# A change to a kernel

A Trainium2 kernel in raw Bass. Each change is traced through the code before it is run; then its result is given, and at the end why.

## The inputs

From the reference program:

~~~python
kernel_name = 'mk_adj_preln_d2_adj_r2_81eb5b'
_drawn_inputs = setup_inputs
def setup_inputs(seed: int=0):
    np.random.seed(seed)
    _w = jnp.asarray
    def _rec_inputs():
        import jax
        import jax.numpy as jnp
        _gk = jax.random.key(seed)
        x = -0.0005207 + 1.001 * jax.random.normal(jax.random.fold_in(_gk, 1), (8192, 128), jnp.float32)
        _w = (1.0 + jnp.arange(8192, dtype=jnp.float32)) ** (-0.5)
        _w = _w / _w.mean()
        _pij = jnp.clip(0.000488281 * _w[:, None] * _w[None, :], 0.0, 1.0)
        _a = jax.random.uniform(jax.random.fold_in(_gk, 2), (8192, 8192)) < _pij
        adj = _a.astype(jnp.int32)
        return (x, adj)
    x, adj = _rec_inputs()
    def _L0_gnn_setup():
        import jax, jax.numpy as jnp
        import numpy as np
        N = 4096
        D_IN = 128
        D_OUT = 128
        NEG_INF = -9000000000000000.0
        key = jax.random.key(seed)
        k1, k2, k3, k4 = jax.random.split(key, 4)
        node_features = jax.random.normal(k1, (N, D_IN), dtype=jnp.float32)
        adjacency_matrix = jax.random.randint(k2, (N, N), 0, 2, dtype=jnp.int32)
        W = jax.random.normal(k3, (D_OUT, D_IN), dtype=jnp.float32) / np.sqrt(D_IN)
        b_W = jnp.zeros((D_OUT,), dtype=jnp.float32)
        a_vec = jax.random.normal(k4, (2 * D_OUT,), dtype=jnp.float32) / np.sqrt(2 * D_OUT)
        b_a = jnp.zeros((1,), dtype=jnp.float32)
        return {'node_features': node_features, 'adjacency_matrix': adjacency_matrix, 'W': W, 'b_W': b_W, 'a_vec': a_vec, 'b_a': b_a}
    _L0_gnn_all = _L0_gnn_setup()
    _L0_gnn_in = {k: v for k, v in _L0_gnn_all.items() if k in ('W', 'b_W', 'a_vec', 'b_a')}
    del _L0_gnn_all
    def _L1_gnn_setup():
        import jax, jax.numpy as jnp
        import numpy as np
        N, F_IN, F_OUT = (4096, 128, 128)
        ALPHA = 0.2
        NEG = -9000000000000000.0
        key = jax.random.key(seed)
        k1, k2, k3, k4, k5 = jax.random.split(key, 5)
        h = jax.random.normal(k1, (N, F_IN), dtype=jnp.float32)
        adj = jax.random.randint(k2, (N, N), 0, 2, dtype=jnp.int32)
        W_w = jax.random.normal(k3, (F_IN, F_OUT), dtype=jnp.float32) / np.sqrt(F_IN)
        W_b = jax.random.normal(k4, (F_OUT,), dtype=jnp.float32) * 0.01
        a = jax.random.normal(k5, (2 * F_OUT, 1), dtype=jnp.float32) / np.sqrt(2 * F_OUT)
        return {'h': h, 'adj': adj, 'W_w': W_w, 'W_b': W_b, 'a': a}
    _L1_gnn_all = _L1_gnn_setup()
    _L1_gnn_in = {k: v for k, v in _L1_gnn_all.items() if k in ('W_w', 'W_b', 'a')}
    del _L1_gnn_all
    return {'x': x, 'adj': adj, 'L0_gnn_W': _L0_gnn_in['W'], 'L0_gnn_b_W': _L0_gnn_in['b_W'], 'L0_gnn_a_vec': _L0_gnn_in['a_vec'], 'L0_gnn_b_a': _L0_gnn_in['b_a'], 'L1_gnn_W_w': _L1_gnn_in['W_w'], 'L1_gnn_W_b': _L1_gnn_in['W_b'], 'L1_gnn_a': _L1_gnn_in['a']}
def setup_inputs(seed=0):
    import zlib
    import numpy as np
    out = dict(_drawn_inputs(seed))
    spreads = {'L0_gnn_b_W': (0.0, 0.1)}
    factors = {'L1_gnn_W_b': 6.954}
    for name, (base, spread) in spreads.items():
        noise = np.random.default_rng([zlib.crc32(name.encode()), seed]).standard_normal(out[name].shape)
        drawn = base * np.exp(spread * noise) if base else spread * noise
        out[name] = jnp.asarray(drawn.astype(out[name].dtype))
    for name, factor in factors.items():
        out[name] = (out[name] * factor).astype(out[name].dtype)
    return out
~~~

## The kernel

This version passes the check below. Parts that the changes do not touch are left out, as marked.

~~~python
import concourse.bass as bass
from concourse import mybir
from contextlib import ExitStack
import math
NODES = 8192
DIM = 128
LAYERS = 2
EPS = 1e-5
TILE = 128
TILES = NODES // TILE
ONE, POS_T, NEG_S = DIM, DIM + 1, DIM + 2
EXT = DIM + 3
# ... lines 13 to 18 left out
WORDS = NODES // PLANES
BANK = 512
QUARTERS = 4
QCOLS = NODES // QUARTERS
# ... lines 23 to 33 left out
X_GROUPS = TILES // X_GROUP
NODE_ROUNDS = 7
class EdgeList:
    def __init__(self, ident, tile, part, parts, cap, groups, chunks, base):
# ... lines 38 to 43 stand in the diff
        parts = 8 if t == 0 else 2 if t < 4 else 1
        cap = 48 if t == 0 else 32 if t < 8 else 24 if t < 20 else 16
        groups = 0 if t == 0 else 16 if t < 8 else 8
        mean = EDGES_PER_ROW * NODES * (math.sqrt(t + 1) - math.sqrt(t)) / math.sqrt(TILES) / parts
        chunks = math.ceil((mean + MARGIN * math.sqrt(mean)) / TILE)
        for part in range(parts):
            lists.append(EdgeList(len(lists), t, part, parts, cap, groups, chunks, base))
# ... lines 51 to 56 stand in the diff
MAX_PICKS = max(e.cap * e.chunks for e in LISTS)
class Unit:
    def __init__(self, tile, lists, first, last):
        self.tile, self.lists, self.first, self.last = tile, lists, first, last
def plan_rounds():
    heavy, light = list(range(12)), list(range(12, TILES))
    order = light[-10:]
    rest = light[:-10]
    for i in range(12):
        order += [heavy[i]] + rest[3 * i:3 * i + 3]
    order += rest[36:]
    extract = {}
    for k, t in enumerate(order):
        if t:
            extract.setdefault(k + 1, []).extend(OF_TILE[t])
        else:
            for v, e in enumerate(OF_TILE[0]):
                extract.setdefault(k + 3 + 4 * v, []).append(e)
    n = 0
    for k in sorted(extract):
        extract[k].sort(key=lambda e: e.tile == 0)
        for e in extract[k]:
            e.order, e.round = n, k
            n += 1
    units = []
    for t in range(TILES):
        if t == 0:
            units += [Unit(0, [e], i == 0, i == len(OF_TILE[0]) - 1) for i, e in enumerate(OF_TILE[0])]
        else:
            units.append(Unit(t, OF_TILE[t], True, True))
    waiting = sorted(units, key=lambda u: u.lists[-1].order)
    sums, k, budget = {}, NODE_ROUNDS + 1, 0
# ... lines 89 to 95 stand in the diff
                break
            if k < TILES and budget < min(size, 14):
                break
            budget -= size
            lists += len(u.lists)
            sums.setdefault(k, []).append(waiting.pop(0))
        k += 1
    return order, extract, units, sums, k
ORDER, EXTRACT, UNITS, SUMS, ROUNDS = plan_rounds()
TURN_0 = ORDER.index(0)
SUM_ORDER = [[u for k in range(ROUNDS) for u in SUMS.get(k, [])], UNITS]
FIRST_UNIT = [0, len(UNITS)]
U_OF = [{id(u): n for n, u in enumerate(us)} for us in SUM_ORDER]
FINISHED = [[u.tile for u in us if u.last] for us in SUM_ORDER]
F_OF = [{t: n for n, t in enumerate(ts)} for ts in FINISHED]
G_OF = []
for _us in SUM_ORDER:
    _n = len(G_OF) * len(LISTS)
    G_OF.append({e.id: _n + i for i, e in enumerate(e for u in _us for e in u.lists)})
GATHERED, SUMMED, _done, _slots = [{}, {}], [{}, {}], 0, [0] * LIST_SLOTS
for _l, _us in enumerate(SUM_ORDER):
    for _u in _us:
        for _e in _u.lists:
            _done += _e.chunks
            _slots[G_OF[_l][_e.id] % LIST_SLOTS] += _e.chunks
            SUMMED[_l][_e.id] = _done
            GATHERED[_l][_e.id] = _slots[G_OF[_l][_e.id] % LIST_SLOTS]
IN_ORDER = [[e for u in us for e in u.lists] for us in SUM_ORDER]
BY_G = IN_ORDER[0] + IN_ORDER[1]
KEPT = [sum(not e.groups and e.order <= n for e in LISTS) for n in range(len(LISTS))]
PARTIAL_OF = [{id(u): sum(not (v.first and v.last) for v in SUM_ORDER[l][:n]) + l * len(OF_TILE[0])
               for n, u in enumerate(SUM_ORDER[l])} for l in range(LAYERS)]
NODES_OF_ROUND = [list(range(TILES * k // NODE_ROUNDS, TILES * (k + 1) // NODE_ROUNDS)) for k in range(NODE_ROUNDS)]
def gat_kernel(nc, x, adj, w_0, b_w_0, a_vec_0, b_a_0, w_1, b_w_1, a_1, out):
    F32, F16, BF16, I32, FP8 = mybir.dt.float32, mybir.dt.float16, mybir.dt.bfloat16, mybir.dt.int32, mybir.dt.float8e4
    ALU, ACT, AX = mybir.AluOpType, mybir.ActivationFunctionType, mybir.AxisListType
    ds = bass.ds
    table = [nc.dram_tensor(f"node_table_{l}", (NODES, TABLE), F32, kind="Internal").ap() for l in range(LAYERS)]
    st_dram = [nc.dram_tensor(f"t_and_neg_s_{l}", (2, NODES), F32, kind="Internal").ap() for l in range(LAYERS)]
    x1_dram = nc.dram_tensor("x_after_layer_0", (NODES, DIM), F32, kind="Internal").ap()
    with ExitStack() as ctx:
        def sb(name, shape, dt):
            return ctx.enter_context(nc.sbuf_tensor(name, shape, dt))
# ... lines 139 to 142 left out
        adj_sb = sb("adj_sb", [128, ADJ_SLOTS, HCOLS], I32)
        sign_bytes, gathered_bytes = 2 * NODES, LIST_SLOTS * MAX_CHUNKS * TABLE * 4
        work = sb("work", [128, sign_bytes + gathered_bytes], FP8)
        sign = work[:, 0:sign_bytes].rearrange("p (s c) -> p s c", s=2)
        gathered = work[:, sign_bytes:sign_bytes + gathered_bytes].bitcast(F32).rearrange("p (s c d) -> p s c d", s=LIST_SLOTS, d=TABLE)
        member = sb("member", [128, CHUNKS * TILE], FP8)
# ... lines 149 to 152 left out
        found = sb("found", [128, 2, MAX_CAP], F32)
        found_i = sb("found_i", [128, 2, MAX_CAP], I32)
        word_i = sb("word_i", [128, 2, MAX_CAP], I32)
        bits = sb("bits", [128, 2, MAX_CAP * PLANES], I32)
        column = sb("column", [128, 2, MAX_CAP * PLANES], F32)
# ... lines 158 to 164 stand in the diff
        rank = sb("rank", [128, 2, MAX_CHUNKS], F32)
        at_rank = sb("at_rank", [128, 2, MAX_PICKS], F32)
        chosen_sum = sb("chosen_sum", [128, 2, MAX_CHUNKS], F32)
        source = sb("source", [128, CHUNKS], I32)
        row_of = sb("row_of", [128, CHUNKS], F32)
        degree = sb("degree", [128, len(LISTS)], F32)
        tile_degree = sb("tile_degree", [128, 2, 1], F32)
        true_degree = sb("true_degree", [128, QUARTERS * TILES], F32)
        overfull = sb("overfull", [128, len(LISTS)], F32)
# ... lines 174 to 196 left out
        ident_h = sb("ident_h", [128, PLANES, 128], F16)
        averager = sb("averager", [128, 128], F32)
        minus_half = sb("minus_half", [128, 1], F32)
        before = sb("before", [128, 2, 128], F32)
        count_h = sb("count_h", [128, MAX_CHUNKS * TILE], F16)
        word_part = sb("word_part", [128, WORDS], F16)
        bit_word = sb("bit_word", [128, PLANES], I32)
        plane_col = sb("plane_col", [128, PLANES], F32)
        count_s = sb("count_s", [128, MAX_CAP], F32)
# ... lines 206 to 220 left out
        degrees = sb("degrees", [128, 2], F32)
# ... lines 222 to 224 left out
        use_general = sb("use_general", [128, 1], I32)
# ... lines 226 to 234 left out
        cast_done, pack_done, words_kept = sem("cast_done"), sem("pack_done"), sem("words_kept")
        tops_done, degree_known, offset_ready, split_ready, member_ready, list_turned, list_ready = \
            sem("tops_done"), sem("degree_known"), sem("offset_ready"), sem("split_ready"), sem("member_ready"), \
            sem("list_turned"), sem("list_ready")
# ... lines 239 to 245 left out
        s_spread, z_done, leaky_done, prob_done, lone_done, weighted, chunk_summed = \
            sem("s_spread"), sem("z_done"), sem("leaky_done"), sem("prob_done"), sem("lone_done"), sem("weighted"), sem("chunk_summed")
# ... lines 248 to 255 left out
        units_in = [SUMS, {k: [u] for k, u in enumerate(UNITS)}]
        def tiles_of(units):
            return [u.tile for u in units if u.last]
        def lists_of(units):
            return [e for u in units for e in u.lists]
        def finish_index(l, t):
            return TILES * l + F_OF[l][t]
        def node_index(l, t):
            return t if l == 0 else TILES + F_OF[0][t]
# ... lines 265 to 274 left out
        def store_x_new(eng, l, t):
            n = finish_index(l, t)
            eng.wait_ge(x_done, n + 1)
            eng.dma_start(x_dst[l][t * TILE:(t + 1) * TILE, :], x_new[:, n % 4, :]).then_inc(x_stored[n % 4], 16)
# ... lines 279 to 288 left out
        def _(sp):
# ... lines 290 to 300 left out
            for k, t in enumerate(ORDER):
                for h in range(HALVES):
                    n = HALVES * k + h
                    if n >= ADJ_SLOTS:
                        sp.wait_ge(cast_done, QUARTERS // HALVES * (n - ADJ_SLOTS + 1))
# ... lines 306 to 316 left out
        def _(pool):
# ... lines 318 to 357 left out
            def node_sums(l, t):
# ... lines 359 to 365 left out
                else:
                    pool.wait_ge(summed_h, m)
                    pool.tensor_tensor(h_sum[:], h_sum[:], ext[:, m % EXT_SLOTS, 0:DIM], ALU.add).then_inc(summed_h, 1)
                pool.tensor_copy(nat_v[:, :, t:t + 1], ext[:, m % EXT_SLOTS, POS_T:NEG_S + 1].rearrange("p (c o) -> p c o", o=1)) \
                    .then_inc(st_kept, 1)
            def gather(l, e):
                g = G_OF[l][e.id]
                pool.wait_ge(list_ready, e.order + 1)
                if g >= LIST_SLOTS:
                    pool.wait_ge(chunk_summed, SUMMED[(g - LIST_SLOTS) // len(LISTS)][BY_G[g - LIST_SLOTS].id])
# ... lines 376 to 400 left out
        def _(pe):
# ... lines 402 to 413 left out
            def pack(k, q):
                pe.wait_ge(cast_done, QUARTERS * k + q + 1)
                if q == 0:
                    if k:
                        before_it = ORDER[k - 1]
                        if before_it:
                            pe.wait_ge(tops_done, max(e.order for e in OF_TILE[before_it]) + 1 - KEPT[max(e.order for e in OF_TILE[before_it])])
# ... lines 421 to 425 left out
                for b in range(PLANES // QUARTERS * q, PLANES // QUARTERS * (q + 1)):
                    for h in range(2):
                        first = WORDS * b + BANK * h
                        mm = pe.matmul(packed[:, BANK * h:BANK * (h + 1)], ident_h[:, b, :], sign[:, k % 2, first:first + BANK],
                                       start=False, stop=(b == PLANES - 1), skip_group_check=True)
                mm.then_inc(pack_done, 1)
            def offsets(e):
                pe.wait_ge(degree_known, e.order + 1)
                if e.order:
                    pe.wait_ge(list_ready, e.order)
                pe.matmul(ps_list[:, 0:1], before[:, 0, :], degree[:, e.id:e.id + 1], start=True, stop=True)
                pe.matmul(ps_list[:, 1:2], before[:, 1, :], degree[:, e.id:e.id + 1], start=True, stop=True).then_inc(offset_ready, 1)
            def turn_list(e):
                pe.wait_ge(split_ready, e.order + 1)
                pe.wait_ge(member_ready, e.order + 1)
                width, p = SEL_C + e.cap, e.order % 2
# ... lines 442 to 447 left out
                mm.then_inc(list_turned, 1)
            def spread_s(l, units):
                lists = lists_of(units)
                if not lists:
                    return
                first = G_OF[l][lists[0].id]
                pe.wait_ge(s_ready, l + 1)
                if first:
                    pe.wait_ge(z_done, first)
                for e in lists:
                    g = G_OF[l][e.id]
                    for c in range(e.chunks):
                        col = MAX_CHUNKS * (g % LIST_SLOTS) + c
                        for part in range(3):
                            mm = pe.matmul(ps_s[:, col:col + 1], member[:, TILE * (e.base + c):TILE * (e.base + c + 1)],
                                           s_parts[:, e.tile, part:part + 1], start=(part == 0), stop=(part == 2), skip_group_check=True)
                    mm.then_inc(s_spread, 1)
            def wait_bank(n):
                l = n // len(UNITS)
                u = SUM_ORDER[l][n % len(UNITS)]
                if u.first and u.last:
                    pe.wait_ge(x_done, finish_index(l, u.tile) + 1)
                else:
                    pe.wait_ge(part_done, PARTIAL_OF[l][id(u)] + 1)
            def sum_unit(l, u):
                n = FIRST_UNIT[l] + U_OF[l][id(u)]
                if n >= 2:
                    wait_bank(n - 2)
                to = acc[n % 2][:, 0:DIM + 1]
                if u.last:
                    pe.wait_ge(lone_done, finish_index(l, u.tile) + 1)
                    pe.wait_ge(mean_kept, l + 1)
                    pe.matmul(to, lone[:, finish_index(l, u.tile) % 2, :], mean_row[:], start=True, stop=False, skip_group_check=True)
                for e in u.lists:
                    g = G_OF[l][e.id]
                    pe.wait_ge(rows_gathered[g % LIST_SLOTS], 16 * GATHERED[l][e.id])
                    for c in range(e.chunks):
                        w = SUMMED[l][e.id] - e.chunks + c
                        pe.wait_ge(weighted, w + 1)
                        pe.matmul(to, weights[:, w % WEIGHT_SLOTS, :], gathered[:, g % LIST_SLOTS, c, 0:DIM + 1],
                                  start=(not u.last and e is u.lists[0] and c == 0), stop=(e is u.lists[-1] and c == e.chunks - 1),
                                  skip_group_check=True).then_inc(chunk_summed, 1)
# ... lines 490 to 505 left out
            for k in range(ROUNDS + 1):
                units, fresh = SUMS.get(k, []), [node_index(1, t) for t in tiles_of(SUMS.get(k - 1, []))]
                lists = EXTRACT.get(k, [])
                if k < NODE_ROUNDS:
# ... lines 510 to 512 left out
                    for q in range(QUARTERS):
                        for m in ms[len(ms) * q // QUARTERS:len(ms) * (q + 1) // QUARTERS]:
# ... lines 515 to 518 left out
                    for e in lists:
                        offsets(e)
                        turn_list(e)
                    continue
                if k == NODE_ROUNDS:
# ... lines 524 to 541 stand in the diff
                        turn(m)
# ... lines 543 to 548 stand in the diff
            close_nodes(1)
            pe.wait_ge(broken_known, 1)
            pe.wait_ge(mean_kept, 2)
            pe.matmul(ps_t[:, 0:n_flags], averager[:], broken[:], start=True, stop=True).then_inc(broken_counted, 1)
            spread_s(1, UNITS[:1])
            for i, u in enumerate(UNITS):
                spread_s(1, UNITS[i + 1:i + 2])
                sum_unit(1, u)
        @block.scalar
        def _(act):
            def cast(k, q):
                n = HALVES * k + q // 2
                act.wait_ge(adj_loaded[n % ADJ_SLOTS], 16 * (n // ADJ_SLOTS + 1))
                if k >= 2:
                    act.wait_ge(pack_done, QUARTERS * (k - 2) + q + 1)
                t, part = ORDER[k], q % 2
                nc.scalar.activation(sign[:, k % 2, QCOLS * q:QCOLS * (q + 1)], adj_sb[:, n % ADJ_SLOTS, QCOLS * part:QCOLS * (part + 1)],
                                     ACT.Relu, saturate=False, accum_out=true_degree[:, QUARTERS * t + q:QUARTERS * t + q + 1]).then_inc(cast_done, 1)
            def keep_words():
                act.wait_ge(pack_done, QUARTERS * (TURN_0 + 1))
                nc.scalar.copy(words_0[:], packed[:]).then_inc(words_kept, 1)
            def copy_turned(m):
                act.wait_ge(turned, m + 1)
                if m >= 2:
                    act.wait_ge(projected, m - 1)
                nc.scalar.copy(centred_t[:, m % 2, :], ps_t[:, 0:DIM]).then_inc(copied, 1)
# ... lines 575 to 578 left out
            def exp(l, e):
                g = G_OF[l][e.id]
                act.wait_ge(leaky_done, g + 1)
                if g >= LIST_SLOTS:
                    act.wait_ge(weighted, SUMMED[(g - LIST_SLOTS) // len(LISTS)][BY_G[g - LIST_SLOTS].id])
                nc.scalar.activation(prob[:, g % LIST_SLOTS, 0:e.chunks], leaky[:, g % LIST_SLOTS, 0:e.chunks], ACT.Exp).then_inc(prob_done, 1)
            def node_0(m):
                if m == 0:
                    copy_turned(0)
                if m + 1 < TILES:
                    copy_turned(m + 1)
                    if (m + 1) % X_GROUP == X_GROUP - 1 and (m + 1) // X_GROUP + X_SLOTS < X_GROUPS:
# ... lines 591 to 596 stand in the diff
                    ms = NODES_OF_ROUND[k]
# ... lines 598 to 627 stand in the diff
                exp(1, e)
        @block.vector
        def _(dve):
            steps = [0]
            def step(ins):
                steps[0] += 1
                ins.then_inc(dve_steps, 1)
                return steps[0]
            def settle(n=None):
                dve.wait_ge(dve_steps, steps[0] if n is None else n)
# ... lines 638 to 651 left out
            def node_centre(m):
# ... lines 653 to 659 left out
                nc.vector.tensor_scalar(var_eps[:, m % 2, :], mean_var[:, m % 2, 1:2], EPS, None, ALU.add).then_inc(var_done, 1)
            def node_ext(m):
# ... lines 662 to 667 left out
                nc.vector.scalar_tensor_tensor(out=ext[:, m % EXT_SLOTS, :], in0=ps_h[:, 0:EXT], scalar=rstd[:, m % 2, 0:1],
                                               in1=bias[m // TILES][:], op0=ALU.mult, op1=ALU.add).then_inc(ext_done, 1)
# ... lines 670 to 677 left out
            for l in range(LAYERS):
# ... lines 679 to 683 left out
                step(nc.vector.tensor_scalar(b_wide[l][:], ident[:], 0.0, b_raw[l][:, 0:1], ALU.mult, ALU.add))
            settle()
# ... lines 686 to 695 left out
            settle()
            for l in range(LAYERS):
                step(nc.vector.tensor_scalar(bias[l][:, ONE:ONE + 1], bias[l][:, ONE:ONE + 1], 1.0, None, ALU.add))
            nc.vector.tensor_tensor(bias[0][:, NEG_S:NEG_S + 1], bias[0][:, NEG_S:NEG_S + 1], b_a_sb[:], ALU.subtract) \
                .then_inc(setup_dve, 1)
            settle()
            dve.wait_ge(setup_dve, LAYERS + 1)
            dve.wait_ge(constants, N_CONST)
            def group_tops(e):
                if not e.groups:
                    return
                dve.wait_ge(pack_done, QUARTERS * (ORDER.index(e.tile) + 1))
                if e.order >= 2:
                    dve.wait_ge(list_ready, e.order - 1)
                stride = e.groups * e.parts
                for i in range(e.groups):
                    first = e.parts * i + e.part
                    ins = nc.vector.max(out=slots[:, e.order % 2, 8 * i:8 * (i + 1)], in_=packed[:, first:WORDS:stride])
                    if i == e.groups - 1:
                        ins.then_inc(tops_done, 1)
                    else:
                        step(ins)
            def largest_of(out, start, other, rounds):
                at = start
                for r in range(rounds):
                    best = step(nc.vector.max(out=out[:, 8 * r:8 * (r + 1)], in_=at))
                    if r < rounds - 1:
# ... lines 723 to 725 left out
                        settle()
                        at = to
            def word_tops(e):
                p = e.order % 2
                if e.groups:
                    dve.wait_ge(tops_done, e.order + 1 - KEPT[e.order])
                    settle()
                    n = 8 * e.groups
                    largest_of(found[:, p, 0:e.cap], slots[:, p, 0:n], [slots_b[:, p, 0:n], slots[:, p, 0:n]], e.cap // 8)
                else:
                    dve.wait_ge(words_kept, 1)
                    if e.order >= 2:
                        dve.wait_ge(list_ready, e.order - 1)
                    n = WORDS // e.parts
                    largest_of(found[:, p, 0:e.cap], words_0[:, e.part:WORDS:e.parts], [slots_b[:, p, 0:n], slots[:, p, 0:n]], e.cap // 8)
            def read_words(e):
                p = e.order % 2
                settle()
                step(nc.vector.tensor_scalar(found_i[:, p, 0:e.cap], found[:, p, 0:e.cap], float(WORDS), None, ALU.mult))
            def read_word(e):
                p = e.order % 2
                settle()
                step(nc.vector.tensor_scalar(word_i[:, p, 0:e.cap], found_i[:, p, 0:e.cap], WORDS - 1, None, ALU.bitwise_and))
            def wide(tile, e):
                return tile[:, e.order % 2, 0:e.cap * PLANES].rearrange("p (s b) -> p s b", b=PLANES)
            def read_bits(e):
                p, shape = e.order % 2, [128, e.cap, PLANES]
                step(nc.vector.tensor_tensor(wide(bits, e), found_i[:, p, 0:e.cap].unsqueeze(2).to_broadcast(shape),
                                             bit_word[:].unsqueeze(1).to_broadcast(shape), ALU.bitwise_and))
            def read_columns(e):
                p, shape = e.order % 2, [128, e.cap, PLANES]
                settle(steps[0] - 1)
                step(nc.vector.tensor_tensor(wide(column, e), word_i[:, p, 0:e.cap].unsqueeze(2).to_broadcast(shape),
                                             plane_col[:].unsqueeze(1).to_broadcast(shape), ALU.add))
            def edge_keys(e):
                p, n = e.order % 2, e.cap * PLANES
                settle()
                step(nc.vector.scalar_tensor_tensor(out=keys[:, p, 0:n], in0=bits[:, p, 0:n], scalar=0.0, in1=column[:, p, 0:n],
                                                    op0=ALU.not_equal, op1=ALU.mult))
            def edge_tops(e):
# ... lines 766 to 777 stand in the diff
                return step(nc.vector.tensor_copy(row_list[:, p, 0:2], ps_list[:, 0:2]))
            def spread_rows(e):
                p, n, width = e.order % 2, e.chunks * TILE, 2 + e.cap
                kept = keep_offsets(e)
                dve.wait_ge(dve_steps, kept)
                high = step(nc.vector.tensor_copy(list_hi[:, p, OFF_C:OFF_C + width], row_list[:, p, 0:width]))
                begin = step(nc.vector.tensor_scalar(begun[:, p, 0:n], count_h[:, 0:n], row_list[:, p, 0:1], None, ALU.is_ge, saturate=False))
                dve.wait_ge(dve_steps, high)
                nc.vector.tensor_tensor(list_lo[:, p, OFF_C:OFF_C + width], row_list[:, p, 0:width], list_hi[:, p, OFF_C:OFF_C + width],
                                        ALU.subtract).then_inc(split_ready, 1)
                dve.wait_ge(dve_steps, begin)
                nc.vector.scalar_tensor_tensor(out=member[:, TILE * e.base:TILE * e.base + n], in0=count_h[:, 0:n],
                                               scalar=row_list[:, p, 1:2], in1=begun[:, p, 0:n], op0=ALU.is_lt, op1=ALU.mult, saturate=False) \
                    .then_inc(member_ready, 1)
                step(nc.vector.tensor_scalar(overfull[:, e.id:e.id + 1], row_list[:, p, 1:2], float(-n), None, ALU.add))
            def choose_sources(e):
                p, c, width = e.order % 2, e.chunks, SEL_C + e.cap
                lists = ps_list[:, 0:width * c].rearrange("p (c w) -> p c w", w=width)
                shape = [128, c, e.cap]
                flat = at_rank[:, p, 0:c * e.cap].rearrange("p (c s) -> p c s", s=e.cap)
                dve.wait_ge(list_turned, e.order + 1)
                step(nc.vector.tensor_tensor(rank[:, p, 0:c], place[:, 0:c], lists[:, :, OFF_C:OFF_C + 1].rearrange("p c o -> p (c o)"),
                                             ALU.subtract))
                step(nc.vector.tensor_copy(row_of[:, e.base:e.base + c], lists[:, :, ROW_C:ROW_C + 1].rearrange("p c o -> p (c o)")))
                settle(steps[0] - 1)
                step(nc.vector.tensor_tensor(flat, count_s[:, 0:e.cap].unsqueeze(1).to_broadcast(shape),
                                             rank[:, p, 0:c].unsqueeze(2).to_broadcast(shape), ALU.is_equal))
                settle()
                step(nc.vector.tensor_tensor(flat, flat, lists[:, :, SEL_C:width], ALU.mult))
                settle()
                step(nc.vector.tensor_reduce(chosen_sum[:, p, 0:c], flat, AX.X, ALU.add))
                settle()
                nc.vector.tensor_scalar(source[:, e.base:e.base + c], chosen_sum[:, p, 0:c], -1.0, 0.0, ALU.add, ALU.max) \
                    .then_inc(list_ready, 1)
            def add_s_and_t(l, e):
                g = G_OF[l][e.id]
                slot = g % LIST_SLOTS
                dve.wait_ge(rows_gathered[slot], 16 * GATHERED[l][e.id])
                if g >= LIST_SLOTS:
                    dve.wait_ge(leaky_done, g - LIST_SLOTS + 1)
                nc.vector.tensor_tensor(z[:, slot, 0:e.chunks], ps_s[:, MAX_CHUNKS * slot:MAX_CHUNKS * slot + e.chunks],
                                        gathered[:, slot, 0:e.chunks, POS_T:POS_T + 1].rearrange("p c o -> p (c o)"), ALU.add) \
                    .then_inc(z_done, 1)
            def leak(l, e):
                g = G_OF[l][e.id]
                slot = g % LIST_SLOTS
                dve.wait_ge(z_done, g + 1)
                if g >= LIST_SLOTS:
                    dve.wait_ge(prob_done, g - LIST_SLOTS + 1)
                nc.vector.scalar_tensor_tensor(out=leaky[:, slot, 0:e.chunks], in0=z[:, slot, 0:e.chunks], scalar=LEAK,
                                               in1=z[:, slot, 0:e.chunks], op0=ALU.mult, op1=ALU.max).then_inc(leaky_done, 1)
            def mark_lone(l, u):
# ... lines 830 to 832 left out
                ids = [e.id for e in OF_TILE[u.tile]]
                of_tile = degree[:, ids[0]:ids[0] + 1]
                dve.wait_ge(degree_known, max(e.order for e in OF_TILE[u.tile]) + 1)
                if len(ids) > 1:
                    step(nc.vector.tensor_reduce(tile_degree[:, n % 2, :], degree[:, ids[0]:ids[-1] + 1], AX.X, ALU.add))
                    settle()
# ... lines 839 to 841 left out
                nc.vector.tensor_scalar(lone[:, n % 2, :], ident[:], of_tile, None, ALU.is_gt).then_inc(lone_done, 1)
            def weigh(l, e):
                g = G_OF[l][e.id]
                slot = g % LIST_SLOTS
                dve.wait_ge(prob_done, g + 1)
                dve.wait_ge(list_ready, e.order + 1)
                for c in range(e.chunks):
                    w = SUMMED[l][e.id] - e.chunks + c
                    if w >= WEIGHT_SLOTS:
                        dve.wait_ge(chunk_summed, w - WEIGHT_SLOTS + 1)
                    nc.vector.tensor_scalar(weights[:, w % WEIGHT_SLOTS, :], row_name[:], row_of[:, e.base + c:e.base + c + 1],
                                            prob[:, slot, c:c + 1], ALU.is_equal, ALU.mult).then_inc(weighted, 1)
            def add_part(l, u):
                n = FIRST_UNIT[l] + U_OF[l][id(u)]
                of = u.lists[-1]
                dve.wait_ge(chunk_summed, SUMMED[l][of.id])
                if u.first and u.last:
                    return
                here = acc[n % 2][:, 0:DIM + 1]
                if u.first:
                    nc.vector.tensor_copy(part_sum[:, 0, :], here).then_inc(part_done, 1)
                else:
                    dve.wait_ge(part_done, PARTIAL_OF[l][id(u)])
                    i = OF_TILE[0].index(of)
                    nc.vector.tensor_tensor(part_sum[:, i % 2, :], part_sum[:, 1 - i % 2, :], here, ALU.add).then_inc(part_done, 1)
            def whole(l, u):
                if u.first:
                    n = FIRST_UNIT[l] + U_OF[l][id(u)]
                    return acc[n % 2]
                return part_sum[:, (len(OF_TILE[u.tile]) - 1) % 2, :]
            def invert(l, u):
# ... lines 873 to 876 left out
                if not u.first:
                    dve.wait_ge(part_done, PARTIAL_OF[l][id(u)] + 1)
                nc.vector.reciprocal(rden[:, n % 2, :], whole(l, u)[:, DIM:DIM + 1]).then_inc(rden_done, 1)
            def finish(l, u):
# ... lines 881 to 888 left out
                ins = nc.vector.scalar_tensor_tensor(out=x_new[:, n % 4, :], in0=whole(l, u)[:, 0:DIM], scalar=rden[:, n % 2, :],
                                                     in1=x_old[:, n % 4, :], op0=ALU.mult, op1=ALU.add)
                ins.then_inc(x_done, 1)
            def keep_largest(l, k, values):
                step(nc.vector.tensor_reduce(largest[:, n_limits * l + k:n_limits * l + k + 1], values, AX.X, ALU.max,
                                             apply_absolute_value=True))
            def open_layer(l):
                dve.wait_ge(st_kept, TILES * (l + 1))
                t_all, neg_s = nat[:, 0:TILES], nat[:, TILES:2 * TILES]
                if l:
                    dve.wait_ge(s_spread, len(LISTS))
# ... lines 900 to 911 left out
                settle()
                nc.vector.tensor_copy(s_parts[:, :, 2], s_left[:, 1, :]).then_inc(s_ready, 1)
                dve.wait_ge(mean_ready, l + 1)
                nc.vector.tensor_copy(mean_row[:, 0:DIM], ps_t[:, 0:DIM]).then_inc(mean_kept, 1)
            def mark_broken():
# ... lines 917 to 923 stand in the diff
                settle()
                step(nc.vector.tensor_tensor(broken[:, 0:LAYERS * n_limits], largest[:], limit_row[:], ALU.is_gt))
                step(nc.vector.tensor_tensor(broken[:, n_flags - 2:n_flags - 1], degrees[:, 0:1], degrees[:, 1:2], ALU.not_equal))
                step(nc.vector.tensor_scalar(broken[:, n_flags - 1:n_flags], fullest[:], 0.0, None, ALU.is_gt))
                settle()
                dve.engine_nop().then_inc(broken_known, 1)
            def choose_path():
                dve.wait_ge(broken_counted, 1)
# ... lines 932 to 938 stand in the diff
                read_bits(e)
                read_columns(e)
# ... lines 941 to 948 stand in the diff
                if k < NODE_ROUNDS:
                    for e in lists:
                        group_tops(e)
# ... lines 952 to 957 left out
                    for e in lists:
                        rest_of(e)
                    continue
# ... lines 961 to 970 stand in the diff
                    word_tops(e)
                for m in fresh:
                    node_stats(m)
                for e in head:
                    read_words(e)
                for m in fresh:
                    node_mean(m)
                for e in head:
                    read_word(e)
                for m in fresh:
                    node_centre(m)
# ... lines 982 to 1005 stand in the diff
                    rest_of(e)
            open_layer(1)
            mark_broken()
            choose_path()
            def scores(u):
                dve.wait_ge(s_spread, G_OF[1][u.lists[-1].id] + 1)
                for e in u.lists:
                    add_s_and_t(1, e)
                for e in u.lists:
                    leak(1, e)
            scores(UNITS[0])
            for i, u in enumerate(UNITS):
# ... lines 1018 to 1020 left out
                for e in u.lists:
                    weigh(1, e)
# ... lines 1023 to 1050 left out
            def step(ins):
                done[0] += 1
                assert done[0] <= steps
                ins.then_inc(counter, 1)
                eng.wait_ge(counter, base + done[0])
                eng.nop(nofuse=True)
# ... lines 1057 to 1138 left out
        def _(dve):
            node_steps, row_steps = 5, 7
            with dve.If(dve.value_load(use_general[0:1, 0:1]) > 0):
                for l in range(LAYERS):
                    g = G[l]
                    with dve.Fori(0, TILES) as t:
# ... lines 1145 to 1151 left out
                        nc.vector.tensor_scalar(var_eps[:, 0, :], mean_var[:, 0, 1:2], EPS, None, ALU.add).then_inc(g.x_normal, 1)
# ... lines 1153 to 1166 left out
                    with dve.Fori(0, TILES) as t:
# ... lines 1168 to 1184 left out
                        nc.vector.scalar_tensor_tensor(out=x_new[:, 0, :], in0=acc[0][:, 0:DIM], scalar=row_scale,
                                                       in1=x_old[:, 0, :], op0=ALU.mult, op1=ALU.add).then_inc(g.x_done, 1)
# ... lines 1187 to 1189 left out
def kernel(**inputs):
# ... lines 1191 to 1196 left out
    for name in _INS:
        a = _np.ascontiguousarray(inputs[name])
        arrays[f"in_{name}_dram"] = a
        args.append(nc.dram_tensor(f"in_{name}_dram", a.shape, _mybir.dt.from_np(a.dtype), kind="ExternalInput").ap())
    args.append(nc.dram_tensor("out_0_dram", (NODES, DIM), _mybir.dt.float32, kind="ExternalOutput").ap())
# ... lines 1202 to 1204 left out
~~~

## The check

Each version is built for the chip and then run in the instruction-level simulator with its race detector on. The run must end, and the outputs must be finite and agree with the reference within bounds. A version can fail by a data race, a semaphore race, a deadlock, NaN or inf, wrong values, a read of memory that it has not written, or a refusal by the build. The simulator fills memory that was never written with NaN and refuses most reads of bytes that still belong to an earlier tile. The race detector takes semaphore waits and drains, with what follows from them, as order. Queue order serves between TensorE's matmuls and transposes, except in the row-tile case below; on another engine it does not order a compute instruction's write after an earlier compute instruction's read, whatever the distance. It also counts as data races, when nothing orders them, two engines on one PSUM bank and 32-partition quadrant, reads included; two matmuls from different row tiles of one tiling mode into one bank and quadrant; and two Pool instructions in which different Q7 cores both read or both write the same 16 partitions, the cores being counted from each operand's start partition. A wait on an engine's compute instruction covers its earlier compute instructions. Most reads of SBUF or PSUM bytes last written under another tensor's name are refused, padding included.

## Change 1, to the kernel above

~~~diff
--- before.py
+++ after.py
@@ -38,6 +38,7 @@
         self.id, self.tile, self.part, self.parts = ident, tile, part, parts
         self.cap, self.groups, self.chunks, self.base = cap, groups, chunks, base
         self.order = None
+        self.first = None
 def plan_lists():
     lists, base = [], 0
     for t in range(TILES):
@@ -51,6 +52,9 @@
             base += chunks
     return lists, base
 LISTS, CHUNKS = plan_lists()
+EDGE_SLOTS = 0
+for _e in LISTS:
+    _e.first, EDGE_SLOTS = EDGE_SLOTS, EDGE_SLOTS + _e.cap
 OF_TILE = [[e for e in LISTS if e.tile == t] for t in range(TILES)]
 MAX_CHUNKS = max(e.chunks for e in LISTS)
 MAX_CAP = max(e.cap for e in LISTS)
@@ -89,7 +93,7 @@
     while waiting:
         budget = min(budget + 7, 14)
         lists = 0
-        while waiting and waiting[0].lists[-1].round < k and lists + len(waiting[0].lists) <= 2:
+        while waiting and waiting[0].lists[-1].round + 1 < k and lists + len(waiting[0].lists) <= 2:
             u = waiting[0]
             size = sum(e.chunks for e in u.lists)
             if k < TILES and budget < size and lists:
@@ -158,7 +162,7 @@
         keys = sb("keys", [128, 2, MAX_CAP * PLANES], F32)
         keys_b = column
         row_list = sb("row_list", [128, 2, 2 + MAX_CAP], F32)
-        is_edge = sb("is_edge", [128, 2, MAX_CAP], F32)
+        is_edge = sb("is_edge", [128, EDGE_SLOTS], FP8)
         list_hi = sb("list_hi", [128, 2, SEL_C + MAX_CAP], BF16)
         list_lo = sb("list_lo", [128, 2, SEL_C + MAX_CAP], BF16)
         begun = sb("begun", [128, 2, MAX_CHUNKS * TILE], FP8)
@@ -524,18 +528,18 @@
                     close_nodes(0)
                 if k < TILES:
                     pack(k, 0)
-                spread_s(0, units)
+                for e in lists[:1]:
+                    if e.parts == 1:
+                        offsets(e)
                 if k < TILES:
                     pack(k, 1)
                 if fresh:
                     turn(fresh[0])
-                for e in lists[:1]:
-                    offsets(e)
                 if k < TILES:
                     pack(k, 2)
-                for u in units:
-                    sum_unit(0, u)
                 for e in lists[:1]:
+                    if e.parts > 1:
+                        offsets(e)
                     turn_list(e)
                 for i, m in enumerate(fresh):
                     if i:
@@ -543,6 +547,9 @@
                     project(m)
                 if k < TILES:
                     pack(k, 3)
+                spread_s(0, SUMS.get(k + 1, []))
+                for u in units:
+                    sum_unit(0, u)
                 for e in lists[1:]:
                     offsets(e)
                     turn_list(e)
@@ -591,6 +598,11 @@
                         load_x((m + 1) // X_GROUP + X_SLOTS)
                 if m:
                     store_table(act, 0, m - 1)
+            def cast_ahead(k, q):
+                if k + 1 < TILES:
+                    cast(k + 1, q)
+            for q in range(QUARTERS):
+                cast(0, q)
             for k in range(ROUNDS + 1):
                 units, fresh = SUMS.get(k, []), tiles_of(SUMS.get(k - 1, []))
                 if k < NODE_ROUNDS:
@@ -598,30 +610,26 @@
                     for q in range(QUARTERS):
                         for m in ms[len(ms) * q // QUARTERS:len(ms) * (q + 1) // QUARTERS]:
                             node_0(m)
-                        cast(k, q)
+                        cast_ahead(k, q)
                     continue
                 if k == NODE_ROUNDS:
                     store_table(act, 0, TILES - 1)
                 if k == TURN_0 + 1:
                     keep_words()
-                if k < TILES:
-                    cast(k, 0)
+                cast_ahead(k, 0)
+                for e in lists_of(units):
+                    exp(0, e)
+                cast_ahead(k, 1)
+                for t in fresh:
+                    store_x_new(act, 0, t)
+                for t in fresh:
+                    copy_turned(node_index(1, t))
+                cast_ahead(k, 2)
                 for t in tiles_of(SUMS.get(k - 2, [])):
                     store_table(act, 1, t)
-                if k < TILES:
-                    cast(k, 1)
-                for e in lists_of(units):
-                    exp(0, e)
-                for t in fresh:
-                    store_x_new(act, 0, t)
-                if k < TILES:
-                    cast(k, 2)
-                for t in fresh:
-                    copy_turned(node_index(1, t))
                 for t in tiles_of(SUMS.get(k, [])):
                     load_x_old(act, 0, t)
-                if k < TILES:
-                    cast(k, 3)
+                cast_ahead(k, 3)
             for t in tiles_of(SUMS.get(ROUNDS - 1, [])):
                 store_table(act, 1, t)
             for e in IN_ORDER[1]:
@@ -766,12 +774,19 @@
                 p, n = e.order % 2, e.cap * PLANES
                 settle()
                 largest_of(row_list[:, p, 2:2 + e.cap], keys[:, p, 0:n], [keys_b[:, p, 0:n], keys[:, p, 0:n]], e.cap // 8)
+            def know_degree(e):
+                if e.parts > 1:
+                    return
+                dve.wait_ge(cast_done, QUARTERS * (ORDER.index(e.tile) + 1))
+                nc.vector.tensor_reduce(degree[:, e.id:e.id + 1], true_degree[:, QUARTERS * e.tile:QUARTERS * (e.tile + 1)], AX.X, ALU.add) \
+                    .then_inc(degree_known, 1)
             def count_edges(e):
-                p = e.order % 2
+                p, found_in = e.order % 2, is_edge[:, e.first:e.first + e.cap]
                 settle()
-                step(nc.vector.tensor_scalar(is_edge[:, p, 0:e.cap], row_list[:, p, 2:2 + e.cap], 0.0, None, ALU.is_gt))
-                settle()
-                nc.vector.tensor_reduce(degree[:, e.id:e.id + 1], is_edge[:, p, 0:e.cap], AX.X, ALU.add).then_inc(degree_known, 1)
+                step(nc.vector.tensor_scalar(found_in, row_list[:, p, 2:2 + e.cap], 0.0, None, ALU.is_gt, saturate=False))
+                if e.parts > 1:
+                    settle()
+                    nc.vector.tensor_reduce(degree[:, e.id:e.id + 1], found_in, AX.X, ALU.add).then_inc(degree_known, 1)
             def keep_offsets(e):
                 p = e.order % 2
                 dve.wait_ge(offset_ready, e.order + 1)
@@ -917,7 +932,7 @@
                 for l in range(LAYERS):
                     for k in range(n_limits):
                         step(nc.vector.memset(limit_row[:, n_limits * l + k:n_limits * l + k + 1], LIMITS[k]))
-                step(nc.vector.tensor_reduce(degrees[:, 0:1], degree[:], AX.X, ALU.add))
+                step(nc.vector.tensor_reduce(degrees[:, 0:1], is_edge[:], AX.X, ALU.add))
                 dve.wait_ge(cast_done, QUARTERS * TILES)
                 step(nc.vector.tensor_reduce(degrees[:, 1:2], true_degree[:], AX.X, ALU.add))
                 step(nc.vector.tensor_reduce(fullest[:], overfull[:], AX.X, ALU.max))
@@ -932,7 +947,7 @@
                 step(nc.vector.tensor_reduce(verdict[:], ps_t[:, 0:n_flags], AX.X, ALU.max))
                 settle()
                 nc.vector.tensor_scalar(use_general[:], verdict[:], 0.0, None, ALU.is_gt).then_inc(path_known, 1)
-            def rest_of(e):
+            def find_edges(e):
                 word_tops(e)
                 read_words(e)
                 read_word(e)
@@ -941,8 +956,16 @@
                 edge_keys(e)
                 edge_tops(e)
                 count_edges(e)
+            pending = []
+            def choose_pending():
+                while pending:
+                    choose_sources(pending.pop())
+            def rest_of(e):
+                know_degree(e)
+                choose_pending()
+                find_edges(e)
                 spread_rows(e)
-                choose_sources(e)
+                pending.append(e)
             for k in range(ROUNDS + 1):
                 units, done = SUMS.get(k, []), SUMS.get(k - 1, [])
                 lists, fresh = EXTRACT.get(k, []), [node_index(1, t) for t in tiles_of(done)]
@@ -961,10 +984,19 @@
                 if k == NODE_ROUNDS:
                     open_layer(0)
                 head = lists[:1]
+                for e in lists:
+                    group_tops(e)
+                for e in head:
+                    know_degree(e)
+                choose_pending()
+                if units:
+                    dve.wait_ge(s_spread, G_OF[0][lists_of(units)[-1].id] + 1)
+                for e in lists_of(units):
+                    add_s_and_t(0, e)
                 for u in done:
                     invert(0, u)
-                for e in lists:
-                    group_tops(e)
+                for e in lists_of(units):
+                    leak(0, e)
                 for u in done:
                     finish(0, u)
                 for e in head:
@@ -982,24 +1014,16 @@
                 for e in head:
                     read_bits(e)
                     read_columns(e)
-                if units:
-                    dve.wait_ge(s_spread, G_OF[0][lists_of(units)[-1].id] + 1)
-                for e in lists_of(units):
-                    add_s_and_t(0, e)
-                for e in head:
                     edge_keys(e)
-                for e in lists_of(units):
-                    leak(0, e)
-                for e in head:
                     edge_tops(e)
                     count_edges(e)
                 for u in units:
                     mark_lone(0, u)
-                    for e in u.lists:
-                        weigh(0, e)
                 for e in head:
                     spread_rows(e)
-                    choose_sources(e)
+                    pending.append(e)
+                for e in lists_of(units):
+                    weigh(0, e)
                 for m in fresh:
                     node_ext(m)
                 for e in lists[1:]:
~~~

### Trace

1. The diff, hunk by hunk.
- `EdgeList.first` is added, and `EDGE_SLOTS` is the running sum of `cap`.
- `plan_rounds`: a unit is now summed only if `round + 1 < k`, one round later.
- `is_edge` changes from F32 `[128, 2, MAX_CAP]` to FP8 `[128, EDGE_SLOTS]`.
- PE loop: `offsets` of a one-part head moves before `pack(k, 1)`, that of other heads stays later; `spread_s` runs for `SUMS[k + 1]` after `pack(k, 3)`; `sum_unit` follows it. Touched: `ps_list`, `ps_s`, `acc`.
- ACT: casts run one tile ahead (`cast_ahead`), and exp, stores and copies are reordered. Touched: `sign`, `cast_done`.
- DVE: `know_degree` takes one-part degrees from `true_degree`; `count_edges` writes `is_edge` and increments `degree_known` only for `parts > 1`.
- `mark_broken` sums `is_edge` in place of `degree`.
- `rest_of` is split; `choose_sources` goes through `pending` and is run later by `choose_pending`. Touched: `list_ready`.
- The DVE loop is reordered: `group_tops` for all lists, `know_degree(head)`, `choose_pending`, then scores; `weigh` moves after `spread_rows`.

2. Space and dtype of `is_edge`. Slots: tile 0 gives 8*48 = 384, tiles 1 to 3 give 6*32 = 192, tiles 4 to 7 give 128, tiles 8 to 19 give 288, tiles 20 to 63 give 44*16 = 704. The total is 1696 bytes against 384 before, so growth is 1312 bytes. Values are 0 or 1, exact in FP8, and the reduces write F32 `degree` and `degrees`. Every list's `count_edges` writes its own range `e.first` to `e.first + e.cap`, so `mark_broken` finds all 1696 bytes written on DVE, with `settle` calls between.

3. `degree_known` order. Does the count still reach `e.order + 1` in list order? Each list increments once, in `know_degree` or in `count_edges`. `know_degree(head)` comes before head's work, and the next list's `know_degree` is inside its `rest_of`, after head's `count_edges`. So the count follows the order, and `offsets` waiting on `e.order + 1` is sound. `know_degree` waits `cast_done` for its own tile's four quarters before reading `true_degree`.

4. Casting ahead. At round k, `cast(k + 1, q)` waits `pack_done` at `QUARTERS * (k - 1) + q + 1`, which is quarter q of `pack(k - 1)`, the last reader of that `sign` half. PE issues it one round earlier, with no dependence on the new cast. For k = 0 the prologue casts `ORDER[0]` with no `pack_done` wait, and `cast(1, q)` uses the other half. No cycle arises here.

5. `spread_s` one round ahead. Its `member` reads belong to lists with `round + 1 < k + 1`, so round at most k-1; PE has already passed their `turn_list`, which waits `member_ready`. Rewriting of `ps_s` is held by `pe.wait_ge(z_done, first)`, and DVE issues those earlier `add_s_and_t` calls at the start of round k. Closed by that wait.

6. `list_ready` against the deferral. `list_ready` is incremented only in `choose_sources`, which now runs one list late. Three waits on the DVE itself use it: `group_tops` and `word_tops`, both `if e.order >= 2: dve.wait_ge(list_ready, e.order - 1)`, and `weigh`. In PE, `offsets` waits `list_ready >= e.order`. Is each increment issued before its wait on the same queue?
First rounds: round k from 1 to 6 extracts one list, of order k-1. At round 3, order 2: `group_tops` needs `list_ready >= 1`; order 0 was chosen in round 2 by `rest_of`, so the value is 1, with order 1 pending. It passes.

7. Orders by hand. `ORDER` starts with light tiles 54 to 63 (positions 0 to 9), then tile 0 at 10, tiles 12, 13, 14 at 11 to 13, then tile 1 at 14. Extraction is at position + 1, while tile 0's lists land at 13, 17, and so on.
- Rounds 1 to 10: orders 0 to 9.
- Round 11: none. Round 12: tile 12, order 10.
- Round 13: tile 13, order 11, and tile 0 part 0, order 12 (tile 0 sorts last).
- Round 14: tile 14, order 13.
- Round 15: tile 1, `parts = 2`, orders 14 and 15, both with `groups = 16`.

8. Round 13. `group_tops` for order 11 needs `list_ready >= 10`; orders 0 to 9 are chosen, 10 is pending, so the value is 10. Order 12 has `groups = 0` and returns at once. `choose_pending` then handles 10, and `rest_of(12)` calls `choose_pending` for 11 before its `word_tops`, which needs 11 and sees 12. A pair containing tile 0 is safe.

9. Round 14. `group_tops` for order 13 needs 12 and the value is 12. `choose_pending` chooses order 12, making 13. At the end of head's work `pending.append(e)` holds order 13; `lists[1:]` is empty, so nothing flushes it.

10. Round 15. `for e in lists: group_tops(e)` comes before `choose_pending()`. Order 14 needs `list_ready >= 13`, and the value is 13, so it passes. Order 15 needs `list_ready >= 14`. The fourteenth increment is `choose_sources` of order 13, which sits in `pending` and is issued by `choose_pending()` after this loop on the same vector queue. Could another engine raise it? The only printed `.then_inc(list_ready, 1)` is in `choose_sources`. The vector queue is in order (the Trainium skill's page on PSUM calls VectorE's queue strict FIFO), so the wait can never be met. Before the change, `choose_sources` of order 13 ran in round 14, and the value was 14 here.

11. The other engines. PE at `pack(15, 0)` waits `tops_done` for tile 1's last list, order 15, which is never issued, so PE stops too. ACT and Pool follow. Input values play no part: these are static counts.

12. Weighing. Steps 2 to 5 close: the `is_edge` writes, the `degree_known` count, the early casts and the moved spread each have a covering wait. Step 10 is certain on every schedule, at the first two-part tile. No earlier race was found in rounds 0 to 14. The forecast is a hang with the vector engine waiting for `list_ready` 14 at value 13.

Verdict before the run: it deadlocks (chance of passing: 3 in 100).

### Result

The version deadlocked.

~~~text
DeadlockException: Deadlock detected!
simulate(): machine quiescent with 37 timeline(s) still parked — deadlock:
  core 0 I-12282: parked on SemWait { wait: SyncWait { sync_type: semaphore, id: 145, ant_name: Some("leaky_done"), wait_mode: sem_ge_imm, wait_value: Some(12), wait_reg: None }, receive_overhead_ns: 4 }
  core 0 I-131: parked on SemWait { wait: SyncWait { sync_type: semaphore, id: 111, ant_name: Some("cast_done"), wait_mode: sem_ge_imm, wait_value: Some(66), wait_reg: None }, receive_overhead_ns: 0 }
  core 0 I-1362: parked on SemWait { wait: SyncWait { sync_type: semaphore, id: 124, ant_name: Some("var_done"), wait_mode: sem_ge_imm, wait_value: Some(75), wait_reg: None }, receive_overhead_ns: 8 }
  core 0 I-16203: parked on SemWait { wait: SyncWait { sync_type: semaphore, id: 120, ant_name: Some("list_ready"), wait_mode: sem_ge_imm, wait_value: Some(14), wait_reg: None }, receive_overhead_ns: 7 }
[cut]
~~~

## Trying a fix

Step 10 found it: I-16203, parked on `list_ready` at 14, is `group_tops` of order 15, ahead of the `choose_pending()` that raises 14. `leaky_done` 12 is the starved `exp` of list 11. A repair must choose order 13 between the two `group_tops` calls.

~~~diff
--- before.py
+++ after.py
@@ -985,9 +985,10 @@
                     open_layer(0)
                 head = lists[:1]
-                for e in lists:
+                for e in head:
                     group_tops(e)
-                for e in head:
                     know_degree(e)
                 choose_pending()
+                for e in lists[1:]:
+                    group_tops(e)
                 if units:
                     dve.wait_ge(s_spread, G_OF[0][lists_of(units)[-1].id] + 1)
~~~

A head of order n needs `list_ready` n-1, which is reached with n-1 pending; a second list needs n, which `choose_pending()` now supplies from a `turn_list` issued a round earlier. No round holds a third list. Counts and space stay. The remaining risk is hidden after round 15: with two fresh tiles, `weigh` precedes `node_ext` while `sum_unit` follows `project`, which likely blocks if a round's chunks exceed `WEIGHT_SLOTS`. Passing is likelier than not. Chance of passing: 72 in 100.

The patched version passed the check.

The run confirms the reordering: the second list finds its count, and the check passes; the patched version was not run on a chip. The patch cures the fault. It gives up only the second list's `group_tops` ahead of the choice. "Must choose order 13 between the two" is false: `choose_pending()` before both calls would also do. The forecast's `WEIGHT_SLOTS` block was a guess at left-out lines, and the run did not meet it.

## Why change 1 failed

A wait cannot be met by an increment queued behind it on the same in-order queue; the Trainium skill's PSUM page calls VectorE's queue strict FIFO, and the printed code holds no other raiser. Before the change each list's `choose_sources` closed its own turn, so every earlier list's increment stood on the queue ahead of the next round's `group_tops`. A chip would hang too (not run).

The trace in hindsight. Steps 6 to 10 decided it, and step 10 is borne out by the message and by the passing run. The failing run stopped before `mark_broken`, so it did not test the sum over the whole FP8 `is_edge` of step 2, though it ran the first lists' writes and the FP8 reduce of order 12; the patched version kept those lines and ran to the end with them. The trace named no second fault, and none showed.

To carry over. When an increment is deferred to a later call on an in-order queue, list every wait on that semaphore that now comes before the call on the same queue, and every such wait on another engine whose later work the call needs. Count the value at each kind of round, those that handle two items included.
